# A change to a kernel

A Trainium2 kernel in Tile. Each change is traced through the code before it is run; then its result is given, and at the end why.

## The inputs

From the reference program:

~~~python
kernel_name = 'mk_adj_resnorm_d4_adj_128_9e183b'
~~~

The reference program's inputs, by name, type and shape:

~~~text
x: float32 [2708, 128]
adj: float32 [2708, 2708]
L0_gnn_W1: float32 [128, 128]
L0_gnn_b1: float32 [128]
L0_gnn_W2: float32 [128, 128]
L0_gnn_b2: float32 [128]
L1_gnn_W: float32 [128, 128]
L1_gnn_a: float32 [1, 256]
L2_gnn_W: float32 [128, 128]
L2_gnn_b: float32 [128]
L3_gnn_W: float32 [128, 256]
L3_gnn_b: float32 [128]
~~~

## The kernel

This version passes the check below. Parts that the changes do not touch are left out, as marked.

~~~python
from contextlib import ExitStack
import concourse.bass as bass
import concourse.tile as tile
from concourse import mybir
from concourse.masks import make_identity
from concourse._compat import with_exitstack
F32 = mybir.dt.float32
U32 = mybir.dt.uint32
I32 = mybir.dt.int32
BF16 = mybir.dt.bfloat16
AF = mybir.ActivationFunctionType
ALU = mybir.AluOpType
AX = mybir.AxisListType
P = 128
CW = 512
RES = 6
TOPK = 4
BJ = 62
KC = 126
CH = 4
MAGIC = 1.5 * 2**23
OOB = 4095
# ... lines 23 to 25 left out
class Due:
    def __init__(self):
        self.n, self.work = 0, []
    def at(self, n, f, *args):
        self.work.append((n, len(self.work), f, args))
        self.work.sort(key=lambda w: w[:2])
    def tick(self):
        self.n += 1
        while self.work and self.work[0][0] <= self.n:
            _, _, f, args = self.work.pop(0)
# ... lines 36 to 56 left out
):
    nc = tc.nc
    N, D = x.shape
    assert D == P
    T = (N + P - 1) // P
# ... lines 62 to 64 left out
    C = len(starts)
    assert N - starts[-1] <= CW
    FULL = N // P
    LAST = N - FULL * P
    S = T - RES
    NB = (N + BJ - 1) // BJ
    NCH = NB // CH
    NQ = NB // 2
    assert NB == NCH * CH == NQ * 2 and NCH >= 8 and 2 * NCH <= 32 and NB * 2 <= P
    HALF = N // 2
    pw = [min(P, N - t * P) for t in range(T)]
    cw = [b - a for a, b in zip(starts, [*starts[1:], N])]
    cols = [slice(a, a + w) for a, w in zip(starts, cw)]
    assert 0 < LAST <= 32
    GROUPS = 3
    def few(c):
        g = c % GROUPS * 32
        return slice(g, g + LAST)
    chunk_tiles = [range(a // P, (a + w + P - 1) // P) for a, w in zip(starts, cw)]
    const = ctx.enter_context(tc.tile_pool(name="const", bufs=1))
    big = ctx.enter_context(tc.tile_pool(name="big", bufs=1))
# ... lines 86 to 88 left out
    mis_pool = psum.enter_context(tc.tile_pool(name="mis", bufs=2, space=bass.MemoryType.PSUM))
    dram = ctx.enter_context(tc.tile_pool(name="dram", bufs=1, space=bass.MemoryType.DRAM))
    def acc_tile():
        return acc_pool.tile([P, CW], F32, tag="acc", name="acc")
    def mis_tile():
        return mis_pool.tile([P, CW], F32, tag="mis", name="mis")
    res = big.tile([P, RES, N], F32, tag="res", name="res")
    if LAST:
        nc.gpsimd.memset(res[:, RES - 1, :], 0.0)
    SLOTS = 4
    STRIPS = SLOTS * 4 * CW // N
    assert STRIPS >= 3
    ring = big.tile([P, SLOTS * 4 * CW], F32, tag="ring", name="ring")
# ... lines 102 to 110 left out
    ident = const.tile([P, P], F32, tag="ident", name="ident")
# ... lines 112 to 120 left out
    def row_tile(name):
        return big.tile([P, T * D], F32, tag="hT", name=name)
# ... lines 123 to 130 left out
    slots = [ring[:, n * 4 * CW : (n + 1) * 4 * CW].rearrange("p (t k) -> p t k", k=CW) for n in range(SLOTS)]
    taken = [0]
    def strip(n):
        return ring[:, n % STRIPS * N : (n % STRIPS + 1) * N]
    def load_panel(g, c, pool=None):
        if pool is None:
            s = slots[taken[0] % len(slots)]
            taken[0] += 1
        else:
            s = pool.tile([P, 4, CW], F32, tag="strip", name="part")
        nc.sync.dma_start(
            s[:, :, : cw[c]],
            adjT[g * 4 * P : (g + 1) * 4 * P, cols[c]].rearrange("(t p) k -> p t k", p=P),
        )
        return s
    def spread(rows, engine=None):
        for g in range(1, GROUPS):
            (engine or nc.scalar.copy)(rows[few(g)], rows[few(0)])
    def by_panels(weights, done, tick=None, ready=(), first=None):
        ready = list(ready)
# ... lines 151 to 158 left out
        for c in range(C):
            w = cw[c]
            for i in [*(first if first and c == 0 else range(FULL)), *([FULL] if c % GROUPS == 0 else [])]:
# ... lines 162 to 168 left out
                if i < S:
                    if i % 4 == 0:
                        if ready:
                            part = ready.pop(0)
                        else:
                            part = load_panel(i // 4, c)
                    src = part[:, i % 4, :w]
                else:
                    src = res[:, i - S, cols[c]]
# ... lines 178 to 195 left out
    def inv_sqrt_of(dst, src, eps, power=False):
# ... lines 197 to 254 left out
    spot = atile([P], "spot")
# ... lines 256 to 277 left out
    ones_f = atile([P], "ones_f")
# ... lines 279 to 284 left out
    after = atile([T], "after")
# ... lines 286 to 298 left out
    with tc.tile_pool(name="knn", bufs=1) as knn:
# ... lines 300 to 343 left out
        def turn_norms(c, ts, parts):
            ps = mis_tile()
# ... lines 346 to 350 left out
        def add(c, i, src, first=False, last=False):
            nc.tensor.matmul(accs[c][:, : cw[c]], lhsT=y[:, i, :], rhs=src[:, : cw[c]], start=first, stop=last)
# ... lines 353 to 355 left out
        def add_group(c, g, part, last=False):
# ... lines 357 to 376 left out
        G = S // 4
        with (
            tc.tile_pool(name="load", bufs=4) as load,
            tc.tile_pool(name="degp", bufs=2) as degp,
            tc.manual_schedule(engines={nc.tensor.engine}),
        ):
            wait = None
            for c in range(C):
# ... lines 385 to 393 left out
                both = degp.tile([P, 2, CW], F32, tag="both", name="both")
                nc.vector.tensor_add(both[:, :, :w], parts[0][:, :2, :w], parts[0][:, 2:, :w])
                more = [part[:, n : n + 2, :w] for part in parts[1:] for n in (0, 2)]
# ... lines 397 to 422 left out
                wait = (c, c, parts[c] if c < G else None, c == C - 1)
# ... lines 424 to 464 left out
        ps = mis_tile()
# ... lines 466 to 529 left out
        def search_few():
# ... lines 531 to 533 left out
            key = keys.tile([P, N], F32, tag="key", name="key")
            for o, e in ((0, CW), (CW, QUARTER)):
                pk = acc_tile()
                outs = [(pk[32 * g : 32 * g + 32, : e - o], slice(g * QUARTER + o, g * QUARTER + e)) for g in range(4)]
                for ps, cs in outs:
                    nc.tensor.matmul(ps, lhsT=ones3[:, :32], rhs=nsq3[:, cs], start=True, stop=False)
                for ps, cs in outs:
                    nc.tensor.matmul(ps, lhsT=z2[:, :32], rhs=zT[:, cs], start=False, stop=True)
                nc.scalar.copy(key[:, o:e], pk[:, : e - o])
# ... lines 543 to 548 left out
        def join_few(best):
# ... lines 550 to 554 left out
            for g in range(4):
                nc.scalar.copy(found[:LAST, :, 8 * g : 8 * g + 8], best[32 * g : 32 * g + LAST])
# ... lines 557 to 565 left out
            nc.vector.tensor_reduce(spots_f[:LAST], hits[:LAST], AX.X, ALU.add)
            nc.vector.tensor_copy(where[:LAST, FULL, :TOPK], spots_f[:LAST])
        ready = [load_panel(g, 0) for g in range(G)]
        tc.keep_in_program_order(nc.scalar.preload_act_table_set("natural_log_exp_and_others"))
        with tc.tile_pool(name="keys", bufs=3) as keys:
            for n, t in enumerate([*range(4, S), *range(4), *range(S, FULL)]):
# ... lines 572 to 578 left out
                key = keys.tile([P, N], F32, tag="key", name="key")
                pks = [acc_tile() for _ in range(C)]
                def norms(c):
                    cs = cols[c]
                    nc.tensor.matmul(pks[c][:p, : cw[c]], lhsT=ones3[:, :p], rhs=nsq3[:, cs], start=True, stop=False)
                if n:
                    for c in range(C):
                        norms(c)
                for c in range(C) if n else (5, 3, 2, 4, 1, 0):
                    if not n:
                        norms(c)
                    cs = cols[c]
                    nc.tensor.matmul(pks[c][:p, : cw[c]], lhsT=z2[:, :p], rhs=zT[:, cs], start=False, stop=True)
                    nc.scalar.copy(key[:p, cs], pks[c][:p, : cw[c]])
# ... lines 593 to 601 left out
    acc_pool = psum.enter_context(tc.tile_pool(name="acc1", bufs=3, space=bass.MemoryType.PSUM))
    mis_pool = psum.enter_context(tc.tile_pool(name="mis1", bufs=3, space=bass.MemoryType.PSUM))
    js_pool = psum.enter_context(tc.tile_pool(name="places", bufs=1, space=bass.MemoryType.PSUM))
    rk_psum = ExitStack()
    rk_pool = rk_psum.enter_context(tc.tile_pool(name="rk", bufs=1, space=bass.MemoryType.PSUM))
    wide = ctx.enter_context(tc.tile_pool(name="wide", bufs=1))
    xwe = wide.tile([P, T, D + 1], F32, tag="wide", name="xwe")
    sums = ExitStack()
    sum_pool = sums.enter_context(tc.tile_pool(name="sum", bufs=1))
    late = ExitStack()
    got_pool = late.enter_context(tc.tile_pool(name="got", bufs=9, side="right"))
    near_sum_pool = late.enter_context(tc.tile_pool(name="near_sum", bufs=1, side="right"))
    near_sum = near_sum_pool.tile([P, T, D], F32, tag="near_sum", name="near_sum")
    def gather_near(got, t, k):
        p = pw[t]
        nc.gpsimd.indirect_dma_start(
            out=got[:p, :], out_offset=None, in_=y2_rows[:, :],
            in_offset=bass.IndirectOffsetOnAxis(ap=where[:p, t, k : k + 1], axis=0),
            bounds_check=N - 1, oob_is_err=False,
        )
    def sum_near(t):
# ... lines 623 to 625 left out
        for k in range(TOPK - 1):
            got = got_pool.tile([P, D], F32, tag="got", name="got")
            gather_near(got, t, TOPK + k)
            nc.vector.scalar_tensor_tensor(g, got[:p], sim[:p, t, k : k + 1], g, op0=ALU.mult, op1=ALU.add)
    def add_near(c, acc):
        ts = chunk_tiles[c]
        for t in ts:
            p = pw[t]
            o = t * P - starts[c]
            nc.tensor.matmul(
                acc[:, o : o + p], lhsT=near_sum[:p, t, :], rhs=ident[:p, :p], start=False, stop=(t == ts[-1])
            )
    if LAST:
        nc.gpsimd.memset(rr[:, FULL:], 0.0)
        nc.gpsimd.memset(cc[:, FULL:], 0.0)
    c_row = hT
    rows_m = atile([T], "rows_m")
    rows_d = atile([T], "rows_d")
# ... lines 644 to 658 stand in the diff
    def norm0(ts, raw=False):
        po = mis_tile()
        for k, t in enumerate(ts):
            nc.tensor.matmul(
                po[: pw[t], k * D : (k + 1) * D], lhsT=hT[:, t * P : t * P + pw[t]], rhs=w2_sb, start=True, stop=True
            )
        for k, t in enumerate(ts):
            p = pw[t]
            nc.vector.scalar_tensor_tensor(
                xs[:p, t, :], po[:p, k * D : (k + 1) * D], d2inv[:p, t : t + 1], xs[:p, t, :],
                op0=ALU.mult, op1=ALU.add,
            )
        if not raw:
            normalize(ts, xs)
    xTs, masks = {}, {}
    def turn(c, raw=False):
        pt = mis_tile()
        for t in chunk_tiles[c]:
            p, o = P if raw else pw[t], t * P - starts[c]
            nc.tensor.transpose(pt[:, o : o + p], xs[:p, t, :], ident[:p, :p])
        w = len(chunk_tiles[c]) * P if raw else cw[c]
        xTs[c] = sum_pool.tile([P, CW], F32, tag="xT", name="xT", bufs=3)
        nc.scalar.copy(xTs[c][:, :w], pt[:, :w])
    def rc_of(c, p_of):
        ts = chunk_tiles[c]
        po = mis_tile()
# ... lines 685 to 688 left out
    last_ts = chunk_tiles[C - 1]
# ... lines 690 to 697 left out
    def last_rc():
        both = rc_of(C - 1, lambda t: P)
# ... lines 700 to 712 left out
    def turn_c(c):
        pc = mis_tile()
        for t in chunk_tiles[c]:
            o = t * P - starts[c]
            nc.tensor.transpose(pc[:, o : o + P], cc[:, t : t + 1].to_broadcast([P, P]), ident)
        nc.scalar.copy(c_row[:, cols[c]], pc[:, : cw[c]])
    def find_c(c):
        pc = mis_tile()
        nc.tensor.matmul(pc[:, : cw[c]], lhsT=w_c, rhs=xTs[c][:, : cw[c]], start=True, stop=True)
        nc.scalar.copy(c_row[:, cols[c]], pc[:, : cw[c]])
        for t in chunk_tiles[c]:
            p, o = pw[t], t * P - starts[c]
            own = small.tile([P, P], F32, tag="junk", name="own")
            nc.vector.scalar_tensor_tensor(
                own[:p, :p], pc[:p, o : o + p], 1.0, ident[:p, :p], op0=ALU.mult, op1=ALU.mult,
                accum_out=cc[:p, t : t + 1],
            )
    def times_w(c, t):
        p, o = pw[t], t * P - starts[c]
        po = mis_tile()
        nc.tensor.matmul(po[:p, : D + 1], lhsT=xTs[c][:, o : o + p], rhs=wae[:, : D + 1], start=True, stop=True)
        nc.scalar.copy(xwe[:p, t, : D + 1], po[:p, : D + 1])
# ... lines 735 to 743 left out
    def compare(t):
        p, o = pw[t], t * P
        s = cc[:p, t : t + 1]
        mask = masks[t] = sum_pool.tile([P, N], BF16, tag="mask", name="mask", bufs=4)
        m = split.get(t, o + p)
        nc.vector.tensor_scalar(mask[:p, :m], c_row[:p, :m], s, None, op0=ALU.is_ge)
        if m < o + p:
            nc.vector.tensor_scalar(
                mask[:p, m : o + p], c_row[:p, m : o + p], s, 0.0, op0=ALU.is_ge, op1=ALU.add, accum_out=rows_h[:p],
# ... lines 753 to 761 left out
    def rank_rows(t):
        p, w = pw[t], split.get(t, t * P + pw[t])
        junk = sum_pool.tile([P, N], BF16, tag="copy", name="junk")
# ... lines 765 to 772 left out
    def compare_few():
        grid = [P, T, LAST]
        few_m = sum_pool.tile([P, N], BF16, tag="mask", name="few_m", bufs=4)[:, : T * LAST].rearrange(
# ... lines 776 to 785 left out
        nc.vector.tensor_reduce(few_n, few_m, AX.X, ALU.add)
        own_ties(T - 1)
    def find_ranks():
        m = T - 1
        nc.vector.tensor_sub(rk_f[:, :m], after[:, :m], few_n[:, :m])
        nc.vector.tensor_sub(rk_f[:, :m], rk_f[:, :m], rows_d[:, :m])
        nc.vector.tensor_sub(rk_f[:LAST, m:], after[:LAST, m:], rows_d[:LAST, m:])
        nc.vector.tensor_add(rk_f[:, m - 1 : m], rk_f[:, m - 1 : m], rows_h)
        nc.vector.tensor_sub(rk_f[:, : m - 1], rk_f[:, : m - 1], rk[:, : m - 1])
        nc.vector.tensor_add(rk_f[:LAST, m:], rk_f[:LAST, m:], rk[:LAST, m:])
        nc.vector.tensor_add(rk_f[:, :m], rk_f[:, :m], rows_m[:, :m])
    def exp_table():
        tc.keep_in_program_order(nc.scalar.preload_act_table_set("natural_log_exp_and_others"))
    gb_col = atile([T], "gb_col")
    def find_r():
        nc.vector.tensor_copy(rr[:, :l0], xwe[:, :l0, D])
    def negate_r():
        nc.vector.tensor_scalar_mul(neg_r, rr, -1.0)
    def exp_r():
        nc.scalar.activation(e_r, rr, AF.Exp)
        nc.scalar.activation(f_r, rr, AF.Exp, scale=0.01)
        nc.scalar.activation(gb_col, rr, AF.Exp, scale=0.99)
    due = Due()
    at = due.at
# ... lines 810 to 815 stand in the diff
        n = max(due.n + 1, near_at[chunk_tiles[c][-1]] + 3, ended[-1] + 16)
        ended.append(n)
        ts = chunk_tiles[c]
        def finish():
            add_near(c, acc)
            nc.scalar.copy(hT[:, cols[c]], acc[:, : cw[c]])
        at(n, finish)
        if c < C - 1:
            at(n + 2, norm0, ts)
            at(n + 9, turn, c)
            at(n + 11, find_c, c)
            for k, t in enumerate(ts):
                at(n + 13 + 2 * k, compare, t)
                at(n + 14 + 2 * k, times_w, c, t)
                if k == len(ts) - 1:
                    at(n + 14 + 2 * k, keep_xw, c)
                if c == C - 2 and k == len(ts) - 1:
                    behind_last.append(t)
                else:
                    at(n + 16 + 2 * k, rank_rows, t)
                if t:
                    at(n + (20 if c < C - 2 else 18) + 2 * k, rank_columns, t)
        else:
            for t in behind_last:
                at(n + 1, rank_rows, t)
            at(n + 2, norm0, ts, True)
            at(n + 2, turn, c, True)
            at(n + 2, exp_table)
            at(n + 2, find_r)
            at(n + 3, last_stats)
            at(n + 3, last_rc)
            at(n + 3, turn_c, c)
            at(n + 3, negate_r)
            for k, t in enumerate(ts[:-1]):
                at(n + 4 + k, compare, t)
                at(n + 4 + k, rank_rows, t)
                at(n + 5 + k, rank_columns, t)
            at(n + 3 + len(ts), compare_few)
            at(n + 4 + len(ts), exp_r)
    with tc.manual_schedule(engines={nc.tensor.engine, nc.vector.engine, nc.scalar.engine}):
        by_panels(
            rows_of(y2), end_pass2, due.tick, ready, [*range(S - 4), *range(S, T - 2), *range(S - 4, S), T - 2]
        )
# ... lines 859 to 870 stand in the diff
    val_b = lwx.tile([P, T, 3, NB], F32, tag="lw", name="val_b")
    plain = lwx.tile([P, 2], F32, tag="plain", name="plain")
    SOON = 14
    def fetch_xw(xws, q):
        nc.gpsimd.indirect_dma_start(
            out=xws[:, q, :], out_offset=None, in_=xw_rows[:, :],
            in_offset=bass.IndirectOffsetOnAxis(ap=row_j[:, q : q + 1], axis=0), bounds_check=N - 1,
            oob_is_err=False,
        )
    with tc.tile_pool(name="rank", bufs=1) as rank:
        def rtile(shape, name, dt=F32):
            return rank.tile([P] + shape, dt, tag=name, name=name)
        lc = rtile([T, 32], "lc")
        nc.gpsimd.memset(lc[:, :, 2 * NCH :], 0.0)
        order = ExitStack()
        order.enter_context(tc.manual_schedule(engines={nc.tensor.engine, nc.vector.engine, nc.scalar.engine}))
        def turned(col, n0):
            ps = mis_tile()
            for k in range(n0, min(n0 + 4, NQ)):
                nc.tensor.transpose(ps[:, (k - n0) * P : (k - n0 + 1) * P], col[:, k : k + 1].to_broadcast([P, P]), ident)
            return ps
        def on_all(row, col, n0=0, n1=NQ):
            for n in range(n0, n1, 4):
                ps, e = turned(col, n), min(row.shape[-1] - n * P, CW)
                nc.scalar.copy(row[:, n * P : n * P + e], ps[:, :e])
        find_ranks()
        rk_psum.close()
        cnt_pool = psum.enter_context(tc.tile_pool(name="cnt", bufs=1, space=bass.MemoryType.PSUM))
        def pick_c(ranks, name):
            n = ranks.shape[-1]
            first = row_tile(name)[:, : n * T].rearrange("p (n t) -> p n t", t=T)
            grid = [P, n, T]
            nc.vector.tensor_tensor(
                first, rk_f[:, None, :].to_broadcast(grid), ranks[:, :, None].to_broadcast(grid), op=ALU.is_equal
            )
            nc.vector.tensor_mul(first, first, cc[:, None, :].to_broadcast(grid))
            c_part = rtile([n], "c_part_" + name)
            nc.vector.tensor_reduce(c_part, first, AX.X, ALU.add)
            return c_part
        def to_all(c_part):
            n = c_part.shape[-1]
            out = mis_tile()
            nc.tensor.matmul(out[:, :n], lhsT=ones_f, rhs=c_part, start=True, stop=True)
            return out
        head = pick_c(edge[:, 0:NB:CH], "head")
        gb = wide.tile([P, T * D], F32, tag="wide", name="gb")[:, :N]
        on_all(gb, gb_col, 0, 8)
        c_head = to_all(head)
        on_all(gb, gb_col, 8, 16)
        lone_part = rtile([1], "lone_part")
        lone_all = rtile([1], "lone_all")
        c_cut = rtile([NCH], "c_cut")
        nc.vector.tensor_copy(c_cut, c_head[:, :NCH])
        nc.vector.memset(c_cut[:, 0:1], 3.0e38)
        cut = rank.tile([P, T, NCH], F32, tag="ge", name="cut")
        grid = [P, T, NCH]
# ... lines 927 to 929 left out
        lc_v = lc[:, :, : 2 * NCH].rearrange("p t (a v) -> p t a v", v=2)
# ... lines 931 to 934 left out
        spread(lc[:, FULL, :])
        on_all(gb, gb_col, 16, T)
        c_part = pick_c(edge, "first")
        last_norm()
        def last_xw():
            for t in last_ts:
                p = pw[t]
                pt = mis_tile()
                nc.tensor.transpose(pt[:, :p], xs[:p, t, :], ident[:p, :p])
                xT = small.tile([P, P], F32, tag="z", name="xT")
                nc.scalar.copy(xT[:, :p], pt[:, :p])
                po = mis_tile()
                nc.tensor.matmul(po[:p, :D], lhsT=xT[:, :p], rhs=wa_sb, start=True, stop=True)
                row = small.tile([P, P], F32, tag="junk", name="row")
                nc.scalar.copy(row[:p], po[:p, :D])
                nc.gpsimd.dma_start(xw_rows[t * P : t * P + p, :], row[:p])
        def whole(dst, src, n):
            nc.vector.tensor_scalar(dst, src, 1.0 / n, -(n - 1) / (2.0 * n), op0=ALU.mult, op1=ALU.add)
            nc.vector.tensor_scalar(dst, dst, MAGIC, MAGIC, op0=ALU.add, op1=ALU.subtract)
        def turn_of(dst, b, chain):
            whole(chain, b, CH)
            nc.vector.tensor_scalar_mul(dst, b, float(NCH))
            nc.vector.scalar_tensor_tensor(dst, chain, 1.0 - CH * NCH, dst, op0=ALU.mult, op1=ALU.add)
# ... lines 958 to 961 left out
        whole(b_j, rk_f, BJ)
        turn_of(s_j, b_j, chain)
        whole(tile_j, s_j, 2)
        nc.vector.scalar_tensor_tensor(b_j, b_j, -float(BJ), rk_f, op0=ALU.mult, op1=ALU.add)
        nc.vector.scalar_tensor_tensor(b_j, s_j, float(BJ + 2), b_j, op0=ALU.mult, op1=ALU.add)
        nc.vector.scalar_tensor_tensor(b_j, tile_j, -float(P), b_j, op0=ALU.mult, op1=ALU.add)
        nc.vector.tensor_scalar_add(b_j, b_j, 2.0)
        parts = [(t, min(t + 6, T)) for t in range(0, T, 6)]
        def ones_at(at, n, order=iota):
            t0, t1 = parts[n]
            w = t1 - t0
            hot = hot_in[:, n % 3 * 6 * P : (n % 3 * 6 + w) * P].rearrange("p (t k) -> p t k", k=P)
            nc.vector.tensor_tensor(
                hot, order[:, None, :].to_broadcast([P, w, P]), at[:, t0:t1, None].to_broadcast([P, w, P]),
                op=ALU.is_equal,
            )
            return hot
        def into_places(out, hot, values, n):
            width = values.shape[-1] * values.shape[-2]
            t0, t1 = parts[n]
            for t in range(t0, t1):
                nc.tensor.matmul(
                    out[:, :width], lhsT=hot[: pw[t], t - t0, :],
                    rhs=values[: pw[t], t, :, :].rearrange("p a b -> p (a b)"), start=(t == 0), stop=(t == T - 1),
                )
# ... lines 987 to 991 left out
        for n, v in enumerate((node_oob, cc)):
            nc.vector.tensor_mul(val_q[:, :, n, :], in_q, v[:, :, None].to_broadcast(grid_q))
        places = row_tile("hot_in")
        hot_in = places[:, : 3 * 6 * P]
        two_b = places[:, 3 * 6 * P :].bitcast(BF16)[:, : T * NB].rearrange("p (t b) -> p t b", b=NB)
        assert (T * D - 3 * 6 * P) * 2 >= T * NB
        hot = [ones_at(b_j, n) for n in range(3)]
        def ranked(js):
            nc.vector.tensor_scalar_add(row_j, js[:, :NQ], float(OOB))
            nc.vector.tensor_copy(csort, js[:, NQ : 2 * NQ])
            xws = lwx.tile([P, NQ, D], F32, tag="xws", name="xws")
            nc.gpsimd.memset(xws, 0.0)
            for q in range(SOON):
                fetch_xw(xws, q)
            nc.scalar.activation(g_col, csort, AF.Exp, scale=0.99)
            nc.scalar.activation(g_inv, csort, AF.Exp, scale=-0.99)
            return xws
        blk = rtile([T], "blk")
        blk_b = rtile([T], "blk_b", BF16)
        in_b = rtile([T, NB], "in_b", BF16)
        half_t = (T + 1) // 2
        halves = [(0, half_t), (half_t, T)]
        def find_blocks(c_edge):
            for t0, t1 in halves:
                n = t1 - t0
                ge = rtile([half_t, NB], "ge")
                nc.vector.tensor_tensor(
                    ge[:, :n, : NB - 1], c_edge[:, None, 1:NB].to_broadcast([P, n, NB - 1]),
                    neg_r[:, t0:t1, None].to_broadcast([P, n, NB - 1]), op=ALU.is_ge,
                )
                nc.vector.tensor_reduce(blk[:, t0:t1], ge[:, :n, : NB - 1], AX.X, ALU.add)
                nc.vector.tensor_add(blk_b[:, t0:t1], blk[:, t0:t1], dead[:, t0:t1])
            for t0, t1 in halves:
                n = t1 - t0
                nc.vector.tensor_tensor(
                    in_b[:, t0:t1, :], blk_b[:, t0:t1, None].to_broadcast([P, n, NB]),
                    iota_b[:, None, :].to_broadcast([P, n, NB]), op=ALU.is_equal,
                )
            nc.vector.tensor_copy(two_b[:, 0, :], in_b[:, 0, :])
            nc.vector.tensor_add(two_b[:, 1:, :], in_b[:, 1:, :], in_b[:, : T - 1, :])
        neg_e = rtile([T], "neg_e")
        def find_values():
            nc.vector.scalar_tensor_tensor(f_out, deg, 0.0, f_r, op0=ALU.is_gt, op1=ALU.mult)
            nc.vector.tensor_scalar_mul(f_out, f_out, -1.0)
            nc.vector.tensor_add(plain, ident[:, 0:2], ident[:, BJ + 2 : BJ + 4])
            nc.vector.tensor_add(plain[:, 1:2], plain[:, 0:1], plain[:, 1:2])
            nc.vector.tensor_scalar(plain[:, 0:1], plain[:, 1:2], -1.0, 1.0, op0=ALU.mult, op1=ALU.add)
            nc.vector.tensor_scalar_mul(neg_e, e_r, -1.0)
            for n, v in enumerate((node_oob, neg_e, f_r)):
                nc.vector.tensor_mul(val_b[:, :, n, :], in_b, v[:, :, None].to_broadcast([P, T, NB]))
        def flat(v):
            return v.rearrange("p t b -> p (t b)")
        def count():
            out = [cnt_pool.tile([P, CW], F32, tag="cnt", name="cnt"), mis_tile()]
            for ps, (t0, t1) in zip(out, halves):
                turns = [(upper_b, in_b[:, t0:t1, :], t0)]
                for k in range(1, t1, 2):
                    lo = max(t0, k)
                    turns.append((ones_b, two_b[:, lo - k : t1 - k, :], lo))
                for n, (lhs, rhs, lo) in enumerate(turns):
                    nc.tensor.matmul(
                        ps[:, (lo - t0) * NB : (t1 - t0) * NB], lhsT=lhs, rhs=flat(rhs),
                        start=(n == 0), stop=(n == len(turns) - 1), skip_group_check=True,
                    )
            totals = mis_tile()
            ks = range(T - 1, -1, -2)
            for k in ks:
                nc.tensor.matmul(
                    totals[:, :NB], lhsT=ones_b, rhs=two_b[:, k, :], start=(k == ks[0]), stop=(k == ks[-1])
                )
            return out, totals
        pos = rtile([T], "pos")
        def find_places(out, totals):
            nc.vector.reduce_max(cnt_max, totals[:, :NB], AX.X)
            nc.vector.scalar_tensor_tensor(cnt_max, lone_all, float(P), cnt_max, op0=ALU.mult, op1=ALU.add)
            nc.vector.tensor_copy(flag, cnt_max)
            for ps, (t0, t1) in zip(out, halves):
                n = t1 - t0
                at_own = rtile([half_t, NB], "ge")
                nc.vector.tensor_mul(flat(at_own[:, :n, :]), ps[:, : n * NB], flat(in_b[:, t0:t1, :]))
                nc.vector.tensor_reduce(pos[:, t0:t1], at_own[:, :n, :], AX.X, ALU.add)
        def listed(sl):
            lw = lwx.tile([P, NB, BJ + 2], F32, tag="lw", name="lw")
            in_turn = sl[:, : 3 * NB].rearrange("p (v chain m) -> p v m chain", v=3, m=CH)
            for h in range(2):
                nc.vector.tensor_scalar(
                    slot_i[h].rearrange("p (m chain) -> p m chain", m=CH), in_turn[:, 0], 2.0, 2.0 * OOB + h,
                    op0=ALU.mult, op1=ALU.add,
                )
            for n, (v, at) in enumerate(((slot_e, KC), (slot_f, KC + 1))):
                nc.vector.tensor_scalar_add(
                    v.rearrange("p (m chain) -> p m chain", m=CH), in_turn[:, n + 1], ident[:, at : at + 1]
                )
                nc.vector.tensor_copy(lw[:, :, n], v)
            return lw
        def weights(lw, n0):
            g_all = turned(g_col, n0)
            n1 = min(n0 + 4, NQ)
            m = 2 * (n1 - n0)
            b0 = 2 * n0
            w = lw[:, b0 : b0 + m, 2:]
            g = g_all[:, : m * (BJ + 2)].rearrange("p (b j) -> p b j", b=m)[:, :, 2:]
            if n0 // 4 in (1, 3):
                for n in range(m):
                    b = b0 + n
                    nc.scalar.activation(
                        w[:, n], g[:, n], AF.Relu, scale=slot_e[:, b : b + 1], bias=slot_f[:, b : b + 1]
                    )
                return
            nc.vector.tensor_mul(w, g, slot_e[:, b0 : b0 + m, None].to_broadcast([P, m, BJ]))
# ... lines 1102 to 1182 stand in the diff
        if sums:
            nc.scalar.activation(inv, num[:, :w], AF.Ln, scale=plain[:, 0:1], bias=plain[:, 1:2])
        else:
            nc.scalar.activation(inv, num[:, :w], AF.Ln)
        nc.scalar.activation(inv, inv, AF.Exp, scale=-1.0)
        return inv
    def mix_1(w, num, inv, pool):
        err = pool.tile([P, w], F32, tag=f"err{w}", name="err")
        nc.vector.tensor_mul(err, inv, num[:, :w])
        return err
    def mix_2(inv, err):
        nc.vector.scalar_tensor_tensor(inv, err, 2.0, inv, op0=ALU.subtract, op1=ALU.mult)
    def mix_3(w, q, inv, col):
        nc.vector.scalar_tensor_tensor(
            inv, gb[:, col : col + w], g_inv[:, q : q + 1], inv, op0=ALU.max, op1=ALU.mult
        )
    def add_up(w, q, inv, haccs):
        for o in range(0, w, CW):
            e = min(w, o + CW)
            nc.tensor.matmul(
                haccs[:, o:e], lhsT=xws[:, q, :], rhs=inv[:, o:e], start=(q == 0), stop=(q == NQ - 1)
            )
    psum.close()
    adj_half = adjT.rearrange("n (h k) -> (n h) k", h=2)
    WIDE = 2 * CW
    NARROW = HALF - WIDE
    assert 0 < NARROW <= CW
    def block(s):
        return s % NCH * CH + s // NCH
    steps = [(h, q) for h in range(2) for q in range(NQ)]
    rows = {}
    def load(i):
        h, q = steps[i]
        rows[i] = strip(i).rearrange("p (n k) -> p n k", n=2)
        for n in range(2):
            nc.gpsimd.indirect_dma_start(
                out=rows[i][:KC, n, :], out_offset=None, in_=adj_half[:, :],
                in_offset=bass.IndirectOffsetOnAxis(ap=slot_i[h][:KC, 2 * q + n : 2 * q + n + 1], axis=0),
# ... lines 1221 to 1231 stand in the diff
    def dense_layer():
        nonlocal mis_pool, hT
        with (
            tc.tile_pool(name="dense", bufs=1) as dense,
            tc.tile_pool(name="dps", bufs=1, space=bass.MemoryType.PSUM) as dps,
            tc.tile_pool(name="dmis", bufs=2, space=bass.MemoryType.PSUM) as mis_pool,
        ):
            nc.scalar.preload_act_table_set("natural_log_exp_and_others")
            hT = gb
            y2g = carry.rearrange("p (t d) -> p t d", d=D)
            nc.sync.dma_start(y2g[:, :FULL, :], y2_rows[: FULL * P, :].rearrange("(t p) d -> p t d", p=P))
            nc.sync.dma_start(y2g[:LAST, FULL, :], y2_rows[FULL * P :, :])
            load_x(range(T))
            add_bias(b2_sb)
            def strip_of(i, h):
                s = strip(i)[:, :HALF]
                nc.sync.dma_start(s[: pw[i]], adjT[i * P : i * P + pw[i], h * HALF : (h + 1) * HALF])
                return s
            def product(out, weights, i, s):
                for c0 in range(0, HALF, CW):
                    c1 = min(HALF, c0 + CW)
                    nc.tensor.matmul(
                        out[:, c0:c1], lhsT=weights, rhs=s[: pw[i], c0:c1], start=(i == 0), stop=(i == T - 1)
                    )
            for h in range(2):
                hacc = dps.tile([P, 3 * CW], F32, tag="hacc", name="hacc")
                for i in range(T):
                    product(hacc, y2g[: pw[i], i, :], i, strip_of(i, h))
                nc.scalar.copy(hT[:, h * HALF : (h + 1) * HALF], hacc[:, :HALF])
            nc.vector.memset(xws[:, FULL, :], 0.0)
            nc.vector.memset(rr, 0.0)
            nc.vector.memset(csort, 0.0)
            for t in range(T):
# ... lines 1265 to 1269 left out
                for k, w in [*((TOPK + k, sim[:p, t, k : k + 1]) for k in range(TOPK - 1)), (TOPK - 1, fourth[:p])]:
                    got = dense.tile([P, D], F32, tag="got", name="got")
                    gather_near(got, t, k)
                    nc.vector.scalar_tensor_tensor(g[:p], got[:p], w, g[:p], op0=ALU.mult, op1=ALU.add)
                ps = mis_tile()
                nc.tensor.transpose(ps[:, :p], g[:p], ident[:p, :p])
                nc.vector.tensor_add(hT[:, o : o + p], hT[:, o : o + p], ps[:, :p])
            for c in range(C):
                norm0(chunk_tiles[c])
            for t in range(T):
                p = pw[t]
                ps = mis_tile()
                nc.tensor.transpose(ps[:, :p], xs[:p, t, :], ident[:p, :p])
                xT = dense.tile([P, P], F32, tag="xT", name="xT")
                nc.scalar.copy(xT[:, :p], ps[:, :p])
                po = mis_tile()
                nc.tensor.matmul(po[:p, : D + 2], lhsT=xT[:, :p], rhs=wae, start=True, stop=True)
                nc.scalar.copy(xws[:p, t, :], po[:p, :D])
# ... lines 1288 to 1295 left out
            for row, col in ((gb, rr), (carry, csort)):
# ... lines 1297 to 1299 left out
            for h in range(2):
                hacc = dps.tile([P, 3 * CW], F32, tag="hacc", name="hacc")
                for q in range(NQ):
                    num = dps.tile([P, 3 * CW], F32, tag="num", name="num")
                    for i in range(T):
                        wts = dense.tile([P, P], F32, tag="wts", name="wts", bufs=2)
                        nc.vector.tensor_scalar(
                            wts[: pw[i]], carry[: pw[i], q * P : (q + 1) * P],
# ... lines 1308 to 1310 left out
                    if h == 0:
                        nc.scalar.mul(xws[:, q, :], xws[:, q, :], g_col[:, q : q + 1])
                    inv = invert(HALF, num, dense, 1, sums=False)
                    mix_2(inv, mix_1(HALF, num, inv, dense))
                    mix_3(HALF, q, inv, h * HALF)
                    add_up(HALF, q, inv, hacc)
                nc.scalar.copy(mT[:, h * HALF : (h + 1) * HALF], hacc[:, :HALF])
    def block_layer():
        with (
            tc.tile_pool(name="own", bufs=2) as own,
            tc.tile_pool(name="ops", bufs=1, space=bass.MemoryType.PSUM) as ops,
        ):
# ... lines 1323 to 1325 left out
            def find_num(i, piece):
                q, (c0, w, bufs) = steps[i][1], pieces[piece]
                num = nums[i, piece] = ops.tile([P, w], F32, tag=f"num{w}", name="num", bufs=bufs)
                for o in range(0, w, CW):
                    e = min(w, o + CW)
                    for n in range(2):
                        nc.tensor.matmul(
                            num[n * (BJ + 2) : (n + 1) * (BJ + 2), o:e], lhsT=lw[:, 2 * q + n, :],
                            rhs=rows[i][:, n, c0 + o : c0 + e], start=True, stop=True,
# ... lines 1335 to 1337 left out
            def keep(i, piece, err):
                (h, q), (c0, w, _) = steps[i], pieces[piece]
                for n in range(2):
                    b = block(2 * q + n) + 1
                    if b % CH:
                        o = h * HALF + c0
                        nc.sync.dma_start(
                            carry[2 * b : 2 * b + 2, o : o + w], err[n * (BJ + 2) : n * (BJ + 2) + 2, :]
                        )
            def add(i):
                h, q = steps[i]
                if q == 0:
                    haccs[h] = ops.tile([P, 3 * CW], F32, tag="hacc", name="hacc")
                for piece, (c0, w, _) in pieces.items():
                    add_up(w, q, invs[i, piece], haccs[h][:, c0 : c0 + w])
# ... lines 1353 to 1400 left out
    def two_layers(arm, first):
        nonlocal acc_pool, mis_pool, hT
        acc_pool = arm.enter_context(tc.tile_pool(name="acc2", bufs=3, space=bass.MemoryType.PSUM))
        mis_pool = arm.enter_context(tc.tile_pool(name="mis2", bufs=5, space=bass.MemoryType.PSUM))
# ... lines 1405 to 1447 left out
        last = m_rows
# ... lines 1449 to 1471 left out
def kernel(**inputs):
# ... lines 1473 to 1490 left out
    arrays, args = {}, []
    for name, a in ins:
        a = np.ascontiguousarray(a)
        arrays[f"in_{name}"] = a
        args.append(nc.dram_tensor(f"in_{name}", a.shape, mybir.dt.from_np(a.dtype), kind="ExternalInput").ap())
    shape = arrays["in_x"].shape
    args.append(nc.dram_tensor("out_0", shape, F32, kind="ExternalOutput").ap())
# ... lines 1498 to 1501 left out
~~~

## The check

Each version is built for the chip and then run in the instruction-level simulator with its race detector on. The run must end, and the outputs must be finite and agree with the reference within bounds. A version can fail by a data race, a semaphore race, a deadlock, NaN or inf, wrong values, a read of memory that it has not written, or a refusal by the build. The simulator fills memory that was never written with NaN and refuses most reads of bytes that still belong to an earlier tile. Tile gives a tile its slot at its first write; tiles of one tag take their slots in the order in which the code first writes them, while other ready work may be reordered; a deadlock over slots is found when the kernel is built.

## Change 1, to the kernel above

~~~diff
--- before.py
+++ after.py
@@ -644,15 +644,6 @@
     rows_h = atile([1], "rows_h")
     spare = near.rearrange("p t k -> p (t k)")
     few_n, rk_f, neg_r = (spare[:, n * T : (n + 1) * T] for n in range(3))
-    fold, sel = spare[:, 3 * T : 3 * T + 2 * NCH], spare[:, 3 * T + 2 * NCH : 3 * T + 2 * NCH + 2 * NB]
-    nc.vector.memset(rk_f, float(OOB))
-    nc.vector.tensor_add(fold, ident[:, : 2 * NCH], ident[:, 32 : 32 + 2 * NCH])
-    for g in (64, 96):
-        nc.vector.tensor_add(fold, fold, ident[:, g : g + 2 * NCH])
-    nc.vector.memset(sel, 0.0)
-    nc.vector.tensor_copy(
-        sel.rearrange("p (a v) -> p a v", v=2 * CH)[:, :, :2], fold.rearrange("p (a v) -> p a v", v=2)
-    )
     nc.vector.memset(rows_d, 0.0)
     add_bias(b2_sb)
     rk = rk_pool.tile([P, T], F32, tag="rk", name="rk")
@@ -810,6 +801,7 @@
     near_at = [24 + (23 * t) // 5 for t in range(T)]
     for t in range(T):
         at(near_at[t], sum_near, t)
+    at(20, nc.vector.memset, rk_f, float(OOB))
     ended = [-16]
     behind_last = []
     def end_pass2(c, acc):
@@ -859,12 +851,18 @@
         due.flush()
     late.close()
     more = ExitStack()
-    more_pool = more.enter_context(tc.tile_pool(name="more", bufs=2, side="right"))
-    slots += [more_pool.tile([P, 4, CW], F32, tag="more", name="more") for _ in range(2)]
-    taken[0] = 0
-    G = S // 4
-    panels = [(c, g) for c in range(C) for g in range(G)]
-    ready = [load_panel(g, c) for c, g in panels[: len(slots)]]
+    more_pool = more.enter_context(tc.tile_pool(name="more", bufs=3, side="right"))
+    berths = [ring[:, n * HALF : (n + 1) * HALF] for n in range(2 * STRIPS)]
+    berths += [more_pool.tile([P, HALF], F32, tag="more", name="more") for _ in range(3)]
+    AHEAD = len(berths)
+    lines = [(i, h) for h in range(2) for i in range(S)]
+    def line_at(n):
+        return berths[n % AHEAD if n < 3 * AHEAD else AHEAD - 3 + n % 3]
+    def load_line(n):
+        i, h = lines[n]
+        nc.sync.dma_start(line_at(n), adjT[i * P : (i + 1) * P, h * HALF : (h + 1) * HALF])
+    for n in range(AHEAD):
+        load_line(n)
     sums.close()
     lwx = ctx.enter_context(tc.tile_pool(name="lwx", bufs=1))
     val_q = lwx.tile([P, T, 3, NQ], F32, tag="xws", name="val_q")
@@ -1102,81 +1100,105 @@
             nc.vector.tensor_add(w, w, slot_f[:, b0 : b0 + m, None].to_broadcast([P, m, BJ]))
             nc.vector.tensor_scalar_max(w, w, 0.0)
         carry = big.tile([P, NQ * P], F32, tag="y", name="carry")
-        sums_of, begun = {}, set()
-        def part_sum(c, i, g, src, rows=slice(None), last=False):
-            if c not in sums_of:
-                sums_of[c] = acc_tile()
-            nc.tensor.matmul(
-                sums_of[c][32 * g : 32 * g + 32, : cw[c]], lhsT=lc[rows, i, :], rhs=src,
-                start=(c, g) not in begun, stop=last,
-            )
-            begun.add((c, g))
-        def end_sums(c):
-            w = cw[c]
-            tot = rank.tile([P, CW], F32, tag="tot", name="tot")
-            nc.scalar.copy(tot[:, :w], sums_of[c][:, :w])
+        edges = [0, *(HALF * g // 4 + (HALF * g % 4 > 0) for g in range(1, 4)), HALF]
+        span = edges[1]
+        banks = [acc_tile() for _ in range(2)]
+        begun = set()
+        def add_line(i, h, src, last=False):
+            for g in range(4):
+                nc.tensor.matmul(
+                    banks[h][32 * g : 32 * g + 32, : edges[g + 1] - edges[g]], lhsT=lc[:, i, :],
+                    rhs=src[:, edges[g] : edges[g + 1]], start=(h, g) not in begun, stop=last,
+                )
+                begun.add((h, g))
+        def add_last_rows(h):
+            for c in range(C):
+                for g in range(4):
+                    at_g = h * HALF + edges[g]
+                    n0, n1 = max(starts[c], at_g), min(starts[c] + cw[c], h * HALF + edges[g + 1])
+                    if n0 < n1:
+                        nc.tensor.matmul(
+                            banks[h][32 * g : 32 * g + 32, n0 - at_g : n1 - at_g], lhsT=lc[few(c), FULL, :],
+                            rhs=res[few(c), FULL - S, n0:n1], start=False, stop=False,
+                        )
+        HEADS = 96
+        def end_half(h):
+            tot = heads[:, h * span : (h + 1) * span]
+            nc.scalar.copy(tot[:, : edges[4] - edges[3]], banks[h][:, : edges[4] - edges[3]])
+            nc.scalar.copy(tot[:64, edges[4] - edges[3] :], banks[h][:64, edges[4] - edges[3] : span])
+            for g in range(4):
+                w = edges[g + 1] - edges[g]
+                nc.scalar.dma_start(
+                    carry[HEADS : HEADS + 2 * NCH, h * HALF + edges[g] : h * HALF + edges[g + 1]],
+                    tot[32 * g : 32 * g + 2 * NCH, :w],
+                )
+        work = {}
+        def count_lone():
             ps = mis_tile()
-            nc.tensor.matmul(ps[: 2 * NB, :w], lhsT=sel, rhs=tot[:, :w], start=True, stop=True)
-            nc.scalar.copy(carry[: 2 * NB, cols[c]], ps[: 2 * NB, :w])
-        work = {}
-        def between(c, i0):
-            if (c, i0) == (0, 4):
-                last_xw()
-            if (c, i0) == (0, 8):
-                c_edge = to_all(c_part)
-                find_blocks(c_edge)
-                work["js"] = js_pool.tile([P, CW], F32, tag="places", name="js")
-            if (c, i0) == (1, 4):
-                for n in range(3):
-                    into_places(work["js"], hot[n], val_q[:, :, :2, :], n)
+            nc.tensor.matmul(ps[:, :1], lhsT=ones_f, rhs=lone_part, start=True, stop=True)
+            nc.scalar.copy(lone_all, ps[:, :1])
+        def blocks_of_edges():
+            c_edge = to_all(c_part)
+            find_blocks(c_edge)
+            work["js"] = js_pool.tile([P, CW], F32, tag="places", name="js")
+        def in_rank_order(n):
+            into_places(work["js"], hot[n], val_q[:, :, :2, :], n)
+            if n == 2:
                 hot.append(ones_at(b_j, 3))
                 find_values()
-            if (c, i0) == (2, 0):
-                work["counts"] = count()
-            if (c, i0) == (2, 4):
-                into_places(work["js"], hot[3], val_q[:, :, :2, :], 3)
-                find_places(*work["counts"])
-                work["xws"] = ranked(work["js"])
-                hot[:] = [ones_at(pos, n, spot) for n in range(3)]
-            if (c, i0) == (3, 0):
-                work["sl"] = js_pool.tile([P, CW], F32, tag="places", name="sl")
-                for n in range(3):
-                    into_places(work["sl"], hot[n], val_b, n)
+        def counts():
+            work["counts"] = count()
+        def ranks_known():
+            in_rank_order(3)
+            find_places(*work["counts"])
+            work["xws"] = ranked(work["js"])
+            hot[:] = [ones_at(pos, n, spot) for n in range(3)]
+            work["sl"] = js_pool.tile([P, CW], F32, tag="places", name="sl")
+        def in_list_order(n):
+            into_places(work["sl"], hot[n], val_b, n)
+            if n == 2:
                 hot.append(ones_at(pos, 3, spot))
-            if (c, i0) == (3, 4):
-                into_places(work["sl"], hot[3], val_b, 3)
+            if n == 3:
                 work["lw"] = listed(work["sl"])
-            if (c, i0) in ((3, 8), (3, 12), (3, 16), (4, 0), (4, 4), (4, 8)):
-                weights(work["lw"], 4 * work["groups"])
-                work["groups"] += 1
+        def next_weights():
+            weights(work["lw"], 4 * work["groups"])
+            work["groups"] += 1
         work["groups"] = 0
         nc.vector.tensor_reduce(lone_part, lone, AX.X, ALU.add)
-        for c in range(C):
-            w = cw[c]
-            begins = c % GROUPS == 0
-            for i0 in range(0, FULL - 1, 4):
-                if i0 < S:
-                    n = c * G + i0 // 4
-                    part = ready[n] if n < len(ready) else load_panel(i0 // 4, c)
-                for i in range(i0, i0 + 4):
-                    src = part[:, i % 4, :w] if i < S else res[:, i - S, cols[c]]
-                    part_sum(c, i, i % 4, src, last=i0 + 4 >= FULL - 1 and (i % 4 > 0 or not begins))
-                if i0 == 0 and c:
-                    end_sums(c - 1)
-                if i0 + 4 >= FULL - 1 and begins:
-                    for n in range(c, c + GROUPS):
-                        part_sum(n, FULL - 1, n - c, res[:, FULL - 1 - S, cols[n]])
-                    for n in range(c, c + GROUPS):
-                        part_sum(n, FULL, 0, res[few(n), FULL - S, cols[n]], few(n), last=n == c)
-                    if c == 0:
-                        ps = mis_tile()
-                        nc.tensor.matmul(ps[:, :1], lhsT=ones_f, rhs=lone_part, start=True, stop=True)
-                        nc.scalar.copy(lone_all, ps[:, :1])
-                between(c, i0)
+        m_rows = row_tile("m_rows").rearrange("p (t d) -> p t d", d=D)
+        mT = m_rows.rearrange("p t d -> p (t d)")[:, :N]
+        heads = mT[:, HALF : HALF + 2 * span]
+        loaded, held = [0], [0]
+        def line(n):
+            for _ in range(n):
+                at = loaded[0]
+                loaded[0] += 1
+                i, h = lines[at]
+                add_line(i, h, line_at(at), last=at == 2 * S - 1)
+                if at + AHEAD < 2 * S:
+                    load_line(at + AHEAD)
+        def own_line(n):
+            for _ in range(n):
+                h, i = divmod(held[0], FULL - S)
+                held[0] += 1
+                add_line(S + i, h, res[:, i, h * HALF : (h + 1) * HALF], last=held[0] == FULL - S)
+                if held[0] == FULL - S:
+                    end_half(0)
+        turns = [
+            (line, 4), (blocks_of_edges,), (line, 5), (own_line, 2), (last_xw,), (in_rank_order, 0), (line, 2),
+            (in_rank_order, 1), (line, 2), (in_rank_order, 2), (count_lone,), (line, 2), (counts,), (line, 1),
+            (add_last_rows, 0), (own_line, 3), (line, 2), (ranks_known,), (line, 2), (own_line, 1), (in_list_order, 0),
+            (line, 2), (in_list_order, 1), (in_list_order, 2), (line, 2), (own_line, 1), (in_list_order, 3), (line, 1),
+            (next_weights,), (next_weights,), (line, 1), (own_line, 1), (next_weights,), (line, 2), (next_weights,),
+            (own_line, 1), (line, 1), (next_weights,), (line, 1), (next_weights,), (own_line, 1), (add_last_rows, 1),
+            (line, 2),
+        ]
+        for f, *args in turns:
+            f(*args)
+        end_half(1)
+        assert loaded[0] == 2 * S and held[0] == 2 * (FULL - S) and work["groups"] == 6
         xws, lw = work["xws"], work["lw"]
-        end_sums(C - 1)
         order.close()
-    del slots[SLOTS:]
     more.close()
     def invert(w, num, pool, bufs, sums=True):
         inv = pool.tile([P, w], F32, tag=f"inv{w}", name="inv", bufs=bufs)
@@ -1221,11 +1243,8 @@
                 bounds_check=2 * N - 1, oob_is_err=False,
             )
             b = block(2 * q + n)
-            nc.sync.dma_start(
-                rows[i][KC : KC + 2, n, :], carry[2 * b : 2 * b + 2, h * HALF : (h + 1) * HALF]
-            )
-    m_rows = row_tile("m_rows").rearrange("p (t d) -> p t d", d=D)
-    mT = m_rows.rearrange("p t d -> p (t d)")[:, :N]
+            at = 2 * b if b % CH else HEADS + b // CH * 2
+            nc.sync.dma_start(rows[i][KC : KC + 2, n, :], carry[at : at + 2, h * HALF : (h + 1) * HALF])
     mixed = carry.rearrange("p (t d) -> p t d", d=D)
     EARLY = HALF // P
     over = nc.values_load(flag[0:1, 0:1], min_val=0, max_val=N)
~~~

### Trace

1. Hunks in order.
 - The `fold`/`sel` build is removed, and the memset of `rk_f` moves to `at(20, ...)`.
 - Panels become 32 half-row lines in nine berths: six views of `ring` and three `more` tiles.
 - `part_sum`/`end_sums` become `add_line`, `add_last_rows` and `end_half` over two `acc` banks, with four column groups in the four quadrants.
 - `between` becomes a `turns` list.
 - `m_rows` (tag `hT`) is made earlier and its middle holds `heads`.
 - `load` picks row `HEADS + ...` for chain heads.

2. Sizes. The `line` counts in `turns` sum to 4+5+2+2+2+1+2+2+2+2+1+1+2+1+1+2 = 32, and the assert wants 2*S, so S = 16, T = 22, FULL = 21. `0 < LAST <= 32` gives N from 2689 to 2720, and the half-row view wants N even, so HALF lies in 1345..1360. `own_line` counts 2+3+1+1+1+1+1 = 10 = 2*(FULL-S). Six weight groups agree with NQ = 22, so NB = 44 and NCH = 11. 2708 (HALF 1354) serves as the worked value, with other residues covered in step 8.

3. Removed names: does anything printed still use `sel`, `fold`, `sums_of` or `slots[SLOTS:]`? Their printed uses are deleted in the same hunks. The `rk_f` memset on tick 20 precedes `find_ranks()`, which follows the pass. Its first three lines write all but the rows of tile 21 beyond LAST, and the memset covers those. Whether `sum_near` reads `near` is in omitted lines.

4. Berth space: six views of 1354 floats take 8124 of the ring's 8192. STRIPS is 8192 // 2708 = 3. The three `more` tiles need about 16.2 KB against 16.4 KB before. No overrun there.

5. Berth rotation, by hand. AHEAD = 9 and `line_at(n)` is n % 9 below 27, otherwise 6 + n % 3.
 - at = 0 reads berth 0, then loads line 9 into berth 0. Good.
 - at = 15 reads berth 6 and loads line 24 into berth 6.
 - at = 18 loads line 27: 6 + 27 % 3 = berth 6, where line 24 is still unread.
 - at = 19 loads 28 into 7 over 25; at = 20 loads 29 into 8 over 26; at = 21 loads 30 into 6 over 27; at = 22 loads 31 into 7 over 28.
 At at = 24 the matmul reads berth 6, which holds line 30. Lines 24 to 28 are multiplied with the wrong rows of adjacency. Tile orders these writes and reads in code order, so this is a certain value error in half 1's sums, not a race.

6. PSUM grouping. `start=(h, g) not in begun` gives one start per bank and quadrant, from line 0 for half 0. The start clears the whole bank's bits only on the quadrant written, as the Trainium skill's PSUM page states. Lines 0..15 are finished before `add_last_rows(0)` and the third to fifth own lines (4+5+2+2+2+1 = 16), so half 0 is complete when `end_half(0)` runs.

7. `add_last_rows`: `lc[few(c), FULL, :]` starts at partition 0, 32 or 64 as c changes, all into `banks[h]`. Where a chunk boundary falls inside a group, two short-K matmuls from different row tiles write one bank and quadrant back to back. The Trainium skill's PSUM page says such TensorE writes can collide, and Tile gives them queue order only. The removed code sent each `few(n)` to its own bank. This is a possible bank conflict; both streams are on one engine, so whether the race detector marks it is not shown.

8. `end_half`, widths. `edges` holds ceilings of HALF*g/4. For 1354: 0, 339, 677, 1016, 1354, so the widths are 339, 338, 339, 338 and span = 339.
 First copy: `tot[:, : 338]` from all quadrants. Second: `tot[:64, 338:]` from `banks[h][:64, 338:339]`, that is groups 0 and 1.
 Group 1 has only 338 columns, so partitions 32..63 of column 338 were written by no matmul into this tile. The copy reads PSUM outside what the groups wrote.
 Group 2 has 339 columns, but its column 338 is never copied. The loop at g = 2 then issues `nc.scalar.dma_start(..., tot[64:86, :339])`, which reads 22 SBUF elements that nothing has written in `m_rows`.
 Other residues: HALF % 4 == 1 gives m+1, m, m, m, and the `[:64]` copy still reads group 1's unwritten column. HALF % 4 == 3 gives m+1, m+1, m+1, m, and group 2 again lacks its copy. Only a multiple of four escapes these unwritten reads.

9. Does something else fill `tot[64:86, 338]`? `heads` is `mT[:, HALF : HALF + 2 * span]`. The half-1 call writes `heads` from column 339 on, so it does not touch column 338. `m_rows` takes the `hT` slot after `places`, so those bytes carry an earlier tile's contents. No printed line writes them before the DMA.

10. Does the early `m_rows` deadlock? `big` has one buffer for tag `hT`, so the scalar copy in `end_half(0)` waits for the release of `places`, whose last readers are the matmuls of `in_list_order(3)`. Between them PE runs lines, own lines and list matmuls; DVE runs `find_places` and `ones_at`. The scalar activations queued behind the copy feed `g_col`, first needed by `next_weights`, after `in_list_order(3)`. `lone_all` is copied on scalar before `end_half(0)`. No cycle appears; scalar only stalls.

11. `carry` rows: kept rows end at 2*43+1 = 87 and heads occupy 96..117, so they are disjoint. `load` reads `HEADS + b // CH * 2`, matching the order of `lc` columns 2a+v.

12. Weighing. Step 8 reads unwritten bytes on every schedule at the first `end_half(0)`, during the run and before any output. Step 5 is equally certain but produces finite wrong sums seen only later. Step 7 is possible only. The forecast is a refused read of memory not written by its tile, with wrong values next in line.

Verdict before the run: it reads memory that it has not written, or goes out of bounds (chance of passing: 3 in 100).

### Result

The version failed with a data race.

~~~text
PsumBankConflict: PSUM bank conflict (core 0): PE WRITE(acc_3050) and the earlier PE WRITE(acc_3050) both use PSUM bank 0, partitions 32-63, and nothing orders them: the earlier instruction is PE instruction #1496 and engine PE is only synchronized with PE instructions through #1389. PSUM collision: two Tensor Engine matmuls from different row tiles (stationary operands at SBUF partitions 0 and 32, tiling mode 32x32) write the same PSUM bank quadrant (partitions 32-63 and 32-63) without ordering. The PE array runs different row tiles of one tiling mode concurrently; on trn2 this is NRT error 1004 (PSUM_COLLISION) at 4 or more fp32 columns per matmul and silently wrong sums at 1-2 columns.
Prior Instruction I-3248 :  PE Matmult out=[dt.float32@acc_3050_set+16384:[[512, 32], [1, 173]]] in=[dt.float32@res_72_set+13879:[[16248, 20], [1, 173]], dt.float32@lc_2945_set+672:[[704, 20], [1, 32]]] start_tensor_calc=False stop_tensor_calc=False tile_size=(32, 32) tile_position=(0, 32) 
Current Instruction I-3249 :  PE Matmult out=[dt.float32@acc_3050_set+16557:[[512, 32], [1, 165]]] in=[dt.float32@res_72_set+533988:[[16248, 20], [1, 165]], dt.float32@lc_2945_set+23200:[[704, 20], [1, 32]]] start_tensor_calc=False stop_tensor_calc=False tile_size=(32, 32) tile_position=(32, 32) 
~~~

## Trying a fix

Step 7 found this fault. I-3248 and I-3249 are c = 0 and c = 1 in `add_last_rows(0)`, g = 1: LAST = 20, columns 339 to 511 and 512 to 676, row tiles 0 and 32. Three zero-padded full-height stationaries supply one row tile. Steps 5 and 8 also hold and are mended.

~~~diff
--- before.py
+++ after.py
@@ -1104,4 +1104,8 @@
         span = edges[1]
         banks = [acc_tile() for _ in range(2)]
+        few_lc = rtile([GROUPS, 32], "few_lc")
+        nc.vector.memset(few_lc, 0.0)
+        for r in range(GROUPS):
+            nc.vector.tensor_copy(few_lc[few(r), r, :], lc[few(r), FULL, :])
         begun = set()
         def add_line(i, h, src, last=False):
@@ -1119,14 +1123,13 @@
                     if n0 < n1:
                         nc.tensor.matmul(
-                            banks[h][32 * g : 32 * g + 32, n0 - at_g : n1 - at_g], lhsT=lc[few(c), FULL, :],
-                            rhs=res[few(c), FULL - S, n0:n1], start=False, stop=False,
+                            banks[h][32 * g : 32 * g + 32, n0 - at_g : n1 - at_g], lhsT=few_lc[:, c % GROUPS, :],
+                            rhs=res[:, FULL - S, n0:n1], start=False, stop=False,
                         )
         HEADS = 96
         def end_half(h):
             tot = heads[:, h * span : (h + 1) * span]
-            nc.scalar.copy(tot[:, : edges[4] - edges[3]], banks[h][:, : edges[4] - edges[3]])
-            nc.scalar.copy(tot[:64, edges[4] - edges[3] :], banks[h][:64, edges[4] - edges[3] : span])
             for g in range(4):
                 w = edges[g + 1] - edges[g]
+                nc.scalar.copy(tot[32 * g : 32 * g + 32, :w], banks[h][32 * g : 32 * g + 32, :w])
                 nc.scalar.dma_start(
                     carry[HEADS : HEADS + 2 * NCH, h * HALF + edges[g] : h * HALF + edges[g + 1]],
@@ -1176,6 +1179,8 @@
                 i, h = lines[at]
                 add_line(i, h, line_at(at), last=at == 2 * S - 1)
-                if at + AHEAD < 2 * S:
+                if at < 2 * AHEAD:
                     load_line(at + AHEAD)
+                elif 3 * AHEAD - 3 <= at < 2 * S - 3:
+                    load_line(at + 3)
         def own_line(n):
             for _ in range(n):
~~~

All writes into `banks` now use full-height stationaries, so no two row tiles meet there. Rows outside `few(c)` have zero weights, and the printed memset makes the `res` rows finite. The new tile takes 384 bytes per partition where `tot` took 2048. Per-group copies match the widths 339, 338, 339, 338, and lines 27 to 31 load only after their berths are read. Left-out lines and values hidden behind the first fault remain the risk. Chance of passing: 80 in 100.

The patched version passed the check.

The run confirms that the patched version passes; it was not run on a chip. The patch cures the reported fault and keeps the half-row lines and two shared banks. It gives up the 20-row matmuls and adds zero-padded stationaries and two more scalar copies per half. That the other `res` rows stay finite rests partly on left-out loads. No run tested the copy or berth hunks alone, so neither is proven.

## Why change 1 failed

The deciding rule is in the message and the Trainium skill's PSUM page: different row tiles of one mode may not write one bank quadrant at once, even at disjoint columns, and queue order does not keep them apart. Before the change, `part_sum(n, FULL, 0, ..., few(n), ...)` sent each row tile to its own `sums_of[n]`. A chip would be harmed too: the page measures error 1004 at four or more columns.

The trace in hindsight. Step 7 found the pair, then set it aside: "both streams are on one engine, so whether the race detector marks it is not shown". The page it cited leaves the synchronization of different row tiles to software. Step 12 called it "possible only" and put `end_half(0)` first, yet `turns` issues `(add_last_rows, 0)` before the `own_line` call that reaches `end_half(0)`.

`starts` is left out, so the split at column 512 is known only from the message. That some group is split was certain, however. Any two groups together are wider than `CW` = 512, so without a split each chunk could hold only one of the eight groups, and there are six chunks (`(5, 3, 2, 4, 1, 0)`). Neighbouring chunks have different `few(c)`.

Step 8's arithmetic holds: group 2's last column is left uncopied. No run shows that fault, because the conflict came first; the per-group copies of the patched version remove it.

Step 5's berth overwrite also recounts correctly: lines 24 to 28 read later lines' data. Wrong rows were certain but a failing check was not.

To carry over. When short-K matmuls are regrouped into shared PSUM banks, list each one's operand start partition and its output quadrant: two different row tiles of one tiling mode on one bank quadrant conflict, even with disjoint columns on one queue, unless a synchronization orders them.
